# A change to a kernel

A Trainium2 kernel in raw Bass. Each change is traced through the code before it is run; then its result is given, and at the end why.

## The inputs

The reference program's inputs, by name, type and shape:

~~~text
x: float32 [32, 100, 128]
ctx_1024: float32 [32, 1444, 128]
mask_Bx1xSxS2_ik1: int32 [32, 1, 100, 1444]
mask_BxSxS2_ik1: int32 [32, 100, 1444]
mask_B_ik0: int32 [32]
g_xattn: float32 [4]
g_ffn: float32 [4]
L0_xattn_Wq: float32 [128, 128]
L0_xattn_bq: float32 [128]
L0_xattn_Wk: float32 [128, 128]
L0_xattn_bk: float32 [128]
L0_xattn_Wv: float32 [128, 128]
L0_xattn_bv: float32 [128]
L0_xattn_Wo: float32 [128, 128]
L0_xattn_bo: float32 [128]
L0_ffn_router_w: float32 [8, 128]
L0_ffn_rg: float32 [8, 128, 512]
L0_ffn_ru: float32 [8, 128, 512]
L0_ffn_rd: float32 [8, 512, 128]
L0_ffn_sg: float32 [128, 1024]
L0_ffn_su: float32 [128, 1024]
L0_ffn_sd: float32 [1024, 128]
L1_xattn_W_v: float32 [8, 8]
L1_xattn_W_o: float32 [128, 128]
L1_ffn_gw: float32 [128, 32]
L1_ffn_gb: float32 [32]
L1_ffn_w1: float32 [32, 128, 64]
L1_ffn_b1: float32 [32, 64]
L1_ffn_w3: float32 [32, 128, 64]
L1_ffn_b3: float32 [32, 64]
L1_ffn_w2: float32 [32, 64, 128]
L1_ffn_b2: float32 [32, 128]
L1_ffn_sw1: float32 [128, 128]
L1_ffn_sb1: float32 [128]
L1_ffn_sw3: float32 [128, 128]
L1_ffn_sb3: float32 [128]
L1_ffn_sw2: float32 [128, 128]
L1_ffn_sb2: float32 [128]
L2_xattn_Wq: float32 [128, 128]
L2_xattn_bq: float32 [128]
L2_xattn_Wk: float32 [128, 128]
L2_xattn_bk: float32 [128]
L2_xattn_Wv: float32 [128, 128]
L2_xattn_bv: float32 [128]
L2_xattn_ln_gamma: float32 [128]
L2_xattn_ln_beta: float32 [128]
L2_ffn_router_w: float32 [8, 128]
L2_ffn_gate_w: float32 [8, 352, 128]
L2_ffn_up_w: float32 [8, 352, 128]
L2_ffn_down_w: float32 [8, 128, 352]
L3_xattn_Wq: float32 [128, 128]
L3_xattn_Wk: float32 [128, 128]
L3_xattn_Wv: float32 [128, 128]
L3_xattn_Wo: float32 [128, 128]
L3_ffn_W_r: float32 [128, 128]
L3_ffn_W_k: float32 [128, 128]
L3_ffn_W_v: float32 [128, 128]
L3_ffn_mu_r: float32 [128]
L3_ffn_mu_k: float32 [128]
~~~

## The kernel

This version passes the check below. Parts that the changes do not touch are left out, as marked.

~~~python
import numpy as np
from contextlib import ExitStack
import concourse.bass as bass
from concourse import mybir
F32 = mybir.dt.float32
F32R = mybir.dt.float32r
BF16 = mybir.dt.bfloat16
I32 = mybir.dt.int32
ALU = mybir.AluOpType
ACT = mybir.ActivationFunctionType
AX = mybir.AxisListType
B = 32
S = 100
D = 128
# ... lines 15 to 17 left out
GROUPS = 4
HALF = HEADS // 2
KT = -(-KEYS // D)
LAST = KEYS - (KT - 1) * D
# ... lines 22 to 24 left out
BLK = 4
TOK = BLK * S
NBLK = B // BLK
FAR = -1.0e30
def bc(ap, axis, n):
    ap = ap.unsqueeze(axis)
    shape = list(ap.shape)
    shape[axis] = n
    return ap.broadcast_to(shape)
def needed(value):
    return not isinstance(value, int) or value > 0
# ... lines 36 to 39 left out
        self.nc, self.ctx, self.prefix, self.sems = nc, ctx, prefix, []
        ctx.callback(self.clear)
    def sb(self, name, shape, dt=F32):
        return self.ctx.enter_context(self.nc.sbuf_tensor(f"{self.prefix}_{name}", shape, dt))
    def ps(self, name, shape, dt=F32):
        return self.ctx.enter_context(self.nc.psum_tensor(f"{self.prefix}_{name}", shape, dt))
    def sem(self, name):
        self.sems.append(self.nc.alloc_semaphore(f"{self.prefix}_{name}"))
        return self.sems[-1]
# ... lines 49 to 51 left out
            def _(pool):
                self.nc.clear_and_free_semaphores(self.sems)
# ... lines 54 to 84 left out
        st = m.sb("stats", [S, B, 6])
        mean = m.sb("mean", [S, B])
        rstd = m.sb("rstd", [S, B])
        tmp = m.sb("tmp", [S, 4, B])
        xn = m.sb("xn", [S, 2, BLK, D])
        pt = [m.ps(f"pt{i}", [D, TOK]) for i in range(2)]
        dve_step = m.sem("dve_step")
        var_ready = m.sem("var_ready")
        root_ready = m.sem("root_ready")
        xn_ready = m.sem("xn_ready")
        turned = m.sem("turned")
        stored = m.sem("stored")
        block = ctx.enter_context(nc.Block())
# ... lines 98 to 100 left out
            def step(ins):
                steps[0] += 1
                ins.then_inc(dve_step, 1)
                dve.wait_ge(dve_step, steps[0])
# ... lines 105 to 118 left out
        def _(act):
            act.wait_ge(var_ready, 1)
            nc.scalar.activation(tmp[:, 3, :], tmp[:, 0, :], ACT.Sqrt).then_inc(root_ready, 1)
            with act.Fori(0, NBLK // 2) as n:
                for p in range(2):
                    act.wait_ge(turned, n * 2 * BLK + (p + 3) * BLK)
                    nc.scalar.activation(xnT[:, bass.ds((n * 2 + p) * TOK, TOK)], pt[p][:, :],
                                         ACT.Copy).then_inc(stored, 1)
# ... lines 127 to 139 left out
def attention_phase(nc, name, x, xnT, ident, w, dram, scale, gate, mask=None, lens=None):
    with ExitStack() as ctx:
        m = Memory(nc, ctx, name)
        sb, ps, sem = m.sb, m.ps, m.sem
# ... lines 144 to 171 left out
        NP = 4
# ... lines 173 to 206 left out
        weights_in = sem("weights_in")
# ... lines 208 to 222 left out
        dve_step = sem("dve_step")
# ... lines 224 to 229 left out
        block = ctx.enter_context(nc.Block())
# ... lines 231 to 510 left out
            def step(ins):
                steps["at"] += 1
                ins.then_inc(dve_step, 1)
                dve.wait_ge(dve_step, steps["at"])
# ... lines 515 to 673 left out
        def _(pe):
# ... lines 675 to 770 left out
            def concat_turn(b):
                to = ring("concat", b)
                pe.wait_ge(norm_ready, b + 1)
                pe.transpose(to[:, 0:S], concat[:, :], ident[0:S, 0:S]).then_inc(mx_full, 1)
# ... lines 775 to 824 left out
                    if u == V01_AT and b + 1 < B:
                        v_proj("v01", b + 1)
                    if u == V2_AT and b + 1 < B:
                        v_proj("v2", b + 1)
                    if u == K0_AT and b + 2 < B:
                        k_proj("k0", b + 2)
                    if u == K12_AT and b + 2 < B:
                        k_proj("k12", b + 2)
            pv_mm(B - 1, UNITS - 2)
            pv_mm(B - 1, UNITS - 1)
# ... lines 835 to 841 stand in the diff
Y_AT = LAG + 1
def ffn_phase(nc, name, x, ident, w, kind, gate, scratch):
    E = {"capacity": 8, "groups": 32, "first": 8}[kind]
    shared = {"capacity": 8, "groups": 1, "first": 0}[kind]
    routed = {"capacity": 32, "groups": 16, "first": 22}[kind]
    C = shared + routed
    NW = {"capacity": 8, "groups": 16, "first": 22}[kind]
    with ExitStack() as ctx:
        m = Memory(nc, ctx, name)
        sb, ps, sem = m.sb, m.ps, m.sem
        wg_lo, wg_hi = sb("wg_lo", [D, C, D], F32R), sb("wg_hi", [D, C, D], F32R)
        wu_lo, wu_hi = sb("wu_lo", [D, C, D], F32R), sb("wu_hi", [D, C, D], F32R)
        whole = sb("whole", [D, 2, 3, GROUP, D])
        wd_lo, wd_hi = sb("wd_lo", [D, C, D], F32R), sb("wd_hi", [D, C, D], F32R)
        router = sb("router", [D, E])
        before_ = sb("before", [S, S])
        lower = sb("lower", [S, 8, 8])
        rev = sb("rev", [S, E])
        PARTS = [(c, min(C, c + GROUP)) for c in range(0, C, GROUP)]
# ... lines 861 to 873 left out
        st = sb("stats", [S, B, 6])
        mean = sb("mean", [S, B])
        rstd = sb("rstd", [S, B])
        rms = sb("rms", [S, B])
        tmp = sb("tmp", [S, 4, B])
        xn = sb("xn", [S, BLK, D])
        xT = sb("xT", [D, TOK])
        xh, xl = sb("xh", [D, 2, TOK], F32R), sb("xl", [D, 2, TOK], F32R)
        prob = sb("prob", [S, BLK, E])
        expo = sb("expo", [S, BLK, E])
        masked = sb("masked", [S, BLK, E])
        hit = sb("hit", [S, BLK, E])
        key = sb("key", [S, BLK, E])
        chosen = sb("chosen", [S, BLK, E])
        weight = sb("weight", [S, BLK, E])
        col = sb("col", [S, 8, BLK])
        duel = sb("duel", [S, BLK, 8, 8])
        tie = sb("tie", [S, BLK, 8, 8])
        rank = sb("rank", [S, BLK, 8])
        pairs = sb("pairs", [S, BLK * 8, 6])
        group = sb("group", [S, BLK, 8])
        seen = sb("seen", [S, BLK + 1, 8])
        ones = sb("ones", [S, S])
        wT = sb("wT", [E, 2, TOK])
        wb = sb("wb", [D, 2, NW, TOK])
        NH = 4
        gs = sb("gs", [D, 2, TOK])
        hb = sb("hb", [D, NH + C % 2, TOK])
        hh, hl = sb("hh", [D, 2, TOK], F32R), sb("hl", [D, 2, TOK], F32R)
        yT = sb("yT", [D, TOK])
        p_g = [ps(f"g{i}", [D, 512]) for i in range(2)]
        p_u = [ps(f"u{i}", [D, 512]) for i in range(2)]
        p_y = ps("y", [D, 512])
        p_t = ps("t", [D, 512])
        p_r = ps("r", [D, 512])
        p_w = ps("w", [D, 512])
        passed = sem("passed_sp")
        weights_in = sem("weights_in")
        part_in = [sem(f"part_in{i}") for i in range(2)]
        rounded, w_split, xh_ready, xl_ready = sem("rounded"), sem("w_split"), sem("xh_ready"), sem("xl_ready")
        dve_step = sem("dve_step")
        var_ready, root_ready = sem("var_ready"), sem("root_ready")
        xn_ready, xn_turned, xT_ready = sem("xn_ready"), sem("xn_turned"), sem("xT_ready")
        logits_ready, shifted_ready, expo_ready = sem("logits_ready"), sem("shifted_ready"), sem("expo_ready")
        chosen_ready, place_ready, weight_ready = sem("chosen_ready"), sem("place_ready"), sem("weight_ready")
        w_turned, wT_ready, wT_out, wb_in = sem("w_turned"), sem("wT_ready"), sem("wT_out"), sem("wb_in")
        gu_ready, silu_ready, h_ready, hw_ready, down_done = (sem("gu_ready"), sem("silu_ready"), sem("h_ready"),
                                                             sem("hw_ready"), sem("down_done"))
        hh_ready, hl_ready = sem("hh_ready"), sem("hl_ready")
        yT_ready, y_turned, x_done = sem("yT_ready"), sem("y_turned"), sem("x_done")
        block = ctx.enter_context(nc.Block())
# ... lines 925 to 968 left out
            def part_load(p):
                c0, c1 = PARTS[p]
                if needed(3 * (p - 1)):
                    sp.wait_ge(w_split, 3 * (p - 1))
                for k, key_ in enumerate(("wg", "wu", "wd")):
                    sp.dma_start(whole[:, p % 2, k, 0:c1 - c0, :], w[key_][:, c0:c1, :]).then_inc(part_in[p % 2], 16)
# ... lines 975 to 1040 left out
            def round_weights(p):
                act.wait_ge(part_in[p % 2], 48 * (p // 2 + 1))
                c0, c1 = PARTS[p]
                act.activation(wg_hi[:, c0:c1, :], whole[:, p % 2, 0, 0:c1 - c0, :], ACT.Copy).then_inc(rounded, 1)
                act.activation(wu_hi[:, c0:c1, :], whole[:, p % 2, 1, 0:c1 - c0, :], ACT.Copy).then_inc(rounded, 1)
                act.activation(wd_hi[:, c0:c1, :], whole[:, p % 2, 2, 0:c1 - c0, :], ACT.Copy).then_inc(rounded, 1)
# ... lines 1047 to 1054 left out
            def result(n):
                act.wait_ge(down_done, C * num(n) + C)
                if needed(num(n)):
                    act.wait_ge(y_turned, num(n))
                act.activation(yT[:, :], p_y[:, 0:TOK], ACT.Identity, bias=bshared[:, 0:1] if biased else 0.0).then_inc(yT_ready, 1)
            def silu(n, c):
                act.wait_ge(gu_ready, C * num(n) + c + 1)
                if needed(C * num(n) + (c - 1 if c >= 2 else 0)):
                    act.wait_ge(h_ready, C * num(n) + (c - 1 if c >= 2 else 0))
                act.activation(gs[:, c % 2, :], p_g[c % 2][:, 0:TOK], ACT.Silu,
                               bias=bg[:, c:c + 1] if biased else 0.0).then_inc(silu_ready, 1)
# ... lines 1066 to 1090 left out
            def step(ins):
                steps["at"] += 1
                ins.then_inc(dve_step, 1)
                dve.wait_ge(dve_step, steps["loop"] + steps["at"])
# ... lines 1095 to 1207 left out
            def split_weights(p):
                c0, c1 = PARTS[p]
                for k, (low, upper) in enumerate(((wg_lo, wg_hi), (wu_lo, wu_hi), (wd_lo, wd_hi))):
                    dve.wait_ge(rounded, 3 * p + k + 1)
                    nc.vector.tensor_tensor(low[:, c0:c1, :], whole[:, p % 2, k, 0:c1 - c0, :],
                                            upper[:, c0:c1, :].bitcast(F32), ALU.subtract).then_inc(w_split, 1)
# ... lines 1214 to 1227 left out
            def hidden_low(n, c):
                dve.wait_ge(hh_ready, C * num(n) + c + 1)
                nc.vector.tensor_tensor(hl[:, half(n, c), :], hb[:, slot(n, c), :], hh[:, half(n, c), :].bitcast(F32),
                                        ALU.subtract).then_inc(hl_ready, 1)
# ... lines 1232 to 1267 left out
        def _(pe):
            pe.wait_ge(weights_in, LOADED)
            def prepare(n, part):
                if part == 0:
                    for j in range(BLK):
                        pe.wait_ge(xn_ready, BLK * num(n) + j + 1)
                        ins = pe.transpose(p_t[:, j * S:(j + 1) * S], xn[:, j, :], ident[0:S, 0:S])
                    ins.then_inc(xn_turned, 1)
                if part == 1:
                    pe.wait_ge(xT_ready, num(n) + 1)
# ... lines 1278 to 1282 left out
                    ins.then_inc(logits_ready, 1)
                if part == 2 and kind == "capacity":
                    pe.wait_ge(chosen_ready, num(n) + 1)
                    place = p_r[0:S, 256:256 + BLK * E]
                    pe.matmul(place, before_[:, :], chosen[:, :, :].rearrange("p b e -> p (b e)"), start=True, stop=False)
                    pe.matmul(place, ones[:, :], seen[:, 0:BLK, :].rearrange("p b e -> p (b e)"), start=False,
                              stop=True).then_inc(place_ready, 1)
# ... lines 1290 to 1298 left out
            def product(out_, hi, lo, upper, lower_, start=True, stop=True):
                pe.matmul(out_, lo, upper, start=start, stop=False)
                pe.matmul(out_, hi, lower_, start=False, stop=False)
                return pe.matmul(out_, hi, upper, start=False, stop=stop)
            def gate_up(n, c):
                if c == 0:
                    pe.wait_ge(xl_ready, num(n) + 1)
                if opening(n) and c % GROUP == 0:
                    pe.wait_ge(w_split, 3 * (c // GROUP) + 3)
                before = C * num(n) + (c - 1 if c >= 2 else 0)
                if needed(before):
                    pe.wait_ge(silu_ready, before)
                product(p_g[c % 2][:, 0:TOK], wg_hi[:, c, :], wg_lo[:, c, :], xh[:, par(n), :], xl[:, par(n), :])
                if needed(before):
                    pe.wait_ge(h_ready, before)
                product(p_u[c % 2][:, 0:TOK], wu_hi[:, c, :], wu_lo[:, c, :], xh[:, par(n), :], xl[:, par(n), :]).then_inc(gu_ready, 1)
            def down(n, c):
                if c == 0:
                    if needed(num(n)):
                        pe.wait_ge(yT_ready, num(n))
                if c == 1 and biased:
                    pe.matmul(p_y[:, 0:TOK], bd[:, :], wT[:, par(n), :], start=False, stop=False)
                pe.wait_ge(hl_ready, C * num(n) + c + 1)
                product(p_y[:, 0:TOK], wd_hi[:, c, :], wd_lo[:, c, :], hh[:, half(n, c), :], hl[:, half(n, c), :],
                        start=(c == 0), stop=(c == C - 1)).then_inc(down_done, 1)
            def y_turn(n, last):
                pe.wait_ge(yT_ready, num(n) + 1)
                pe.wait_ge(wT_ready, num(n) + (1 if last else 2))
                for j in range(BLK):
                    ins = pe.transpose(p_w[0:S, j * D:(j + 1) * D], yT[:, j * S:(j + 1) * S], ident[:, :])
                ins.then_inc(y_turned, 1)
            def iteration(n, more):
                for c in range(C):
# ... lines 1332 to 1334 left out
                        prepare(nxt(n, 1), AT["pe"].index(c))
                    gate_up(n, c)
                    if c >= LAG or not opening(n):
                        down(*earlier(n, c, LAG))
                if not more:
                    for c in range(C - LAG, C):
                        down(n, c)
                    y_turn(n, True)
            def prologue(n):
# ... lines 1344 to 1349 stand in the diff
        m = Memory(nc, ctx, name)
        sb, ps, sem = m.sb, m.ps, m.sem
        wq, wkT, wv = sb("wq", [D, D]), sb("wkT", [D, D]), sb("wv", [D, D])
        bq, bk, bv = sb("bq", [D, 1]), sb("bk", [D, 1]), sb("bv", [S, D])
        gamma, beta = sb("gamma", [S, D]), sb("beta", [S, D])
        loads = [(wq[:, :], w["wq"]), (wkT[:, :], w["wkT"]), (wv[:, :], w["wv"]), (bq[:, :], w["bq"]), (bk[:, :], w["bk"]),
                 (bv[:, :], w["bv"].partition_broadcast(S)), (gamma[:, :], w["gamma"].partition_broadcast(S)),
                 (beta[:, :], w["beta"].partition_broadcast(S))]
        LOADED = 16 * len(loads)
        ctxT = sb("ctxT", [D, 2, KEYS])
# ... lines 1360 to 1375 left out
        st = sb("stats", [S, B, 6])
        mean, rstd, tmp = sb("mean", [S, B]), sb("rstd", [S, B]), sb("tmp", [S, 4, B])
        p_s = [ps(f"scores{i}", [S, 512]) for i in range(NCH)]
        p_t = [ps(f"turned{i}", [D, 512]) for i in range(2)]
# ... lines 1380 to 1383 left out
        weights_in = sem("weights_in")
# ... lines 1385 to 1390 left out
        turned, turned_out, pv_done, oT_ready = sem("turned"), sem("turned_out"), sem("pv_done"), sem("oT_ready")
        wv_done, con_ready, dve_step = sem("wv_done"), sem("con_ready"), sem("dve_step")
        var_ready, root_ready = sem("var_ready"), sem("root_ready")
        normed, scaled, shifted = sem("normed"), sem("scaled"), sem("shifted")
        block = ctx.enter_context(nc.Block())
# ... lines 1396 to 1406 left out
        def _(sp):
            for dst, src in loads:
                sp.dma_start(dst, src).then_inc(weights_in, 16)
# ... lines 1410 to 1500 left out
            def step(ins):
                steps["at"] += 1
                ins.then_inc(dve_step, 1)
                dve.wait_ge(dve_step, steps["loop"] + steps["at"])
# ... lines 1505 to 1662 left out
def channel_mix_phase(nc, name, x, xnT, ident, w, gate):
    with ExitStack() as ctx:
        m = Memory(nc, ctx, name)
        sb, ps, sem = m.sb, m.ps, m.sem
# ... lines 1667 to 1677 left out
        p_y = [ps(f"y{i}", [S, 512]) for i in range(2)]
        weights_in = sem("weights_in")
        rest_ready, old_ready, mix_ready = sem("rest_ready"), sem("old_ready"), sem("mix_ready")
        rk_done, gate_ready, pos_ready, act_ready = sem("rk_done"), sem("gate_ready"), sem("pos_ready"), sem("act_ready")
        v_done, y_ready, turned, x_done, zeroed = sem("v_done"), sem("y_ready"), sem("turned"), sem("x_done"), sem("zeroed")
        block = ctx.enter_context(nc.Block())
# ... lines 1684 to 1692 left out
        def _(sp):
            for dst, src in loads:
                sp.dma_start(dst, src).then_inc(weights_in, 16)
        @block.gpsimd
        def _(pool):
            pool.memset(old[:, :, :, :, 0:1], 0.0).then_inc(zeroed, 1)
            pool.wait_ge(weights_in, 16 * len(loads))
            pool.tensor_scalar(rest[:, :], mu[:, :], -1.0, 1.0, ALU.mult, ALU.add).then_inc(rest_ready, 1)
# ... lines 1701 to 1738 left out
            def product(n):
                dve.wait_ge(gate_ready, num(n) + 1)
                dve.wait_ge(v_done, num(n) + 1)
                if needed(num(n) - 1):
                    dve.wait_ge(turned, num(n) - 1)
                nc.vector.tensor_tensor(y[:, par(n), :], p_v[par(n)][:, 0:TOK], gated[:, par(n), :], ALU.mult).then_inc(y_ready, 1)
# ... lines 1745 to 1764 left out
        def _(pe):
# ... lines 1766 to 1772 left out
            def value(n):
# ... lines 1774 to 1776 left out
                pe.matmul(p_v[par(n)][:, 0:TOK], wv[:, :], pos[:, par(n), :], start=True, stop=True).then_inc(v_done, 1)
            def turn(n):
                pe.wait_ge(y_ready, num(n) + 1)
                if needed(num(n) - 1):
                    pe.wait_ge(x_done, num(n) - 1)
                for j in range(BLK):
                    ins = pe.transpose(p_y[par(n)][:, j * D:(j + 1) * D], y[:, par(n), j * S:(j + 1) * S], ident[:, :])
                ins.then_inc(turned, 1)
            pe.wait_ge(weights_in, 16 * len(loads))
# ... lines 1786 to 1800 left out
def setup_phase(nc, A, x, ident, gates):
    with ExitStack() as ctx:
# ... lines 1803 to 1806 left out
        block = ctx.enter_context(nc.Block())
        @block.sync
        def _(sp):
            sp.dma_start(x[:, :, :], A["x"]).then_inc(loaded, 16)
            sp.dma_start(ident[:, :], A["ident"]).then_inc(loaded, 16)
            sp.dma_start(g[:, :], A["gates"].partition_broadcast(D)).then_inc(loaded, 16)
            sp.wait_ge(loaded, 48)
        @block.scalar
        def _(act):
            act.wait_ge(loaded, 48)
            nc.scalar.activation(gates[:, :], g[:, :], ACT.Tanh).then_inc(done, 1)
def store_phase(nc, x, out):
    with ExitStack() as ctx:
        stored = ctx.enter_context(nc.semaphore("x_stored"))
        block = ctx.enter_context(nc.Block())
        @block.sync
        def _(sp):
            sp.dma_start(out, x[:, :, :]).then_inc(stored, 16)
            sp.wait_ge(stored, 16)
def flamingo_kernel(nc, A, out):
    with ExitStack() as ctx:
        x = ctx.enter_context(nc.sbuf_tensor("x_res", [S, B, D], F32))
        ident = ctx.enter_context(nc.sbuf_tensor("ident", [D, D], F32))
        gates = ctx.enter_context(nc.sbuf_tensor("gates", [D, 8], F32))
        setup_phase(nc, A, x, ident, gates)
        dram = {"ctxT": A["ctxT"]}
        with nc.sbuf_tensor("xnT_a0", [D, B * S], F32) as xnT:
            layernorm_transposed(nc, "ln_a0", x, xnT, ident)
            w = {k: A["a0_" + k] for k in ("wq", "wk", "wv", "wo", "bq", "bk", "bv", "bo")} | {"blk": A["blk"]}
            attention_phase(nc, "a0", x, xnT, ident, w, dram, DK ** -0.5, gates[0:S, 0:1])
        scratch = [nc.dram_tensor(f"weights_by_token{i}", [32, TOK], F32, kind="Internal").ap() for i in range(2)]
        def ffn(name, kind, layer):
            keys = ("wg", "wu", "wd", "router") + (("bg", "bu", "bd", "bshared", "brouter") if kind == "groups" else ())
# ... lines 1840 to 1846 stand in the diff
            attention_phase(nc, "a1", x, xnT, ident, w, dram, D ** -0.5, gates[0:S, 1:2], mask=(A["mask1"], A["mask1T"]))
        ffn("f1", "groups", 1)
        with nc.sbuf_tensor("xnT_a2", [D, B * S], F32) as xnT:
            layernorm_transposed(nc, "ln_a2", x, xnT, ident)
            w = {k: A["a2_" + k] for k in ("wq", "wkT", "wv", "bq", "bk", "bv", "gamma", "beta")}
            wide_attention_phase(nc, "a2", x, xnT, ident, w, dram | {"mask2": A["mask2"], "ctxn": A["ctxn"]}, gates[0:S, 2:3])
        ffn("f2", "first", 2)
        with nc.sbuf_tensor("xnT_a3", [D, B * S], F32) as xnT:
            layernorm_transposed(nc, "ln_a3", x, xnT, ident)
            w = {k: A["a3_" + k] for k in ("wq", "wk", "wv", "wo")} | {k: A[k] for k in ("blk", "keyno", "iota")}
            attention_phase(nc, "a3", x, xnT, ident, w, dram, DK ** -0.5, gates[0:S, 3:4], lens=A["lens"])
        with nc.sbuf_tensor("xnT_f3", [D, B * S], F32) as xnT:
# ... lines 1859 to 1862 left out
def host_layout(np, inp):
# ... lines 1864 to 1869 left out
    rows = np.arange(D)
    L["blk"] = np.concatenate([(rows[:, None] % 32 // DK == np.arange(4)), (rows[:, None] % 16 == np.arange(HEADS))],
                              axis=1).astype(np.float32)
# ... lines 1873 to 1894 left out
    def first(w):
        return w.reshape(D, -1, D)
# ... lines 1897 to 1937 left out
~~~

## The check

Each version is built for the chip and then run in the instruction-level simulator with its race detector on. The run must end, and the outputs must be finite and agree with the reference within bounds. A version can fail by a data race, a semaphore race, a deadlock, NaN or inf, wrong values, a read of memory that it has not written, or a refusal by the build. The simulator fills memory that was never written with NaN and refuses most reads of bytes that still belong to an earlier tile.

## Change 1, to the kernel above

~~~diff
--- before.py
+++ after.py
@@ -835,7 +835,6 @@
             out_turn(B - 1)
             concat_turn(B - 1)
             out_proj(B - 1)
-CAPACITY = int(1.25 * B * S / 8)
 GROUP = 2
 SPLIT_LAG = 2
 LAG = 3
@@ -1344,6 +1343,535 @@
                 for part in range(4):
                     prepare(n, part)
             all_blocks(pe, prologue, iteration)
+CAPACITY = int(1.25 * B * S / 8)
+SLOT = CAPACITY // 4
+ROW = 132
+FULL = 1 << 20
+QUARTERS = 4
+QB = B // QUARTERS
+def dispatched_ffn_phase(nc, name, x, ident, w, gate, rows_by_slot, rows_by_token):
+    E = 8
+    SHARED, OWN = 8, 4
+    PART = 2
+    AHEAD = 3
+    SPLIT_LAG, DOWN_LAG, Y_LAG, TURN_LAG = 2, 3, 4, 5
+    dense = SHARED * NBLK
+    TILES = dense + OWN * E
+    RINGS = SHARED + OWN * AHEAD
+    LOADS = 2
+    U32 = mybir.dt.uint32
+    with ExitStack() as ctx:
+        m = Memory(nc, ctx, name)
+        sb, ps, sem = m.sb, m.ps, m.sem
+        wg_lo, wg_hi = sb("wg_lo", [D, RINGS, D], F32R), sb("wg_hi", [D, RINGS, D], F32R)
+        wu_lo, wu_hi = sb("wu_lo", [D, RINGS, D], F32R), sb("wu_hi", [D, RINGS, D], F32R)
+        wd_lo, wd_hi = sb("wd_lo", [D, RINGS, D], F32R), sb("wd_hi", [D, RINGS, D], F32R)
+        whole = sb("whole", [D, 2, 3, PART, D])
+        router = sb("router", [D, E])
+        before_ = sb("before", [S, S])
+        lower = sb("lower", [S, 8, 8])
+        st = sb("stats", [S, B, 6])
+        mean = sb("mean", [S, B])
+        rstd = sb("rstd", [S, B])
+        rms = sb("rms", [S, B])
+        tmp = sb("tmp", [S, 4, B])
+        rows = sb("rows", [S, B * 2 * ROW])
+        sent = rows[:, :].rearrange("p (b k r) -> p b k r", b=B, k=2)
+        back = rows[:, 0:2 * B * D].rearrange("p (k r) -> p k r", k=2)
+        xT = sb("xT", [D, 2, TOK])
+        xh, xl = sb("xh", [D, NBLK, TOK], F32R), sb("xl", [D, NBLK, TOK], F32R)
+        prob = sb("prob", [S, QB, E])
+        expo = sb("expo", [S, QB, E])
+        col = sb("col", [S, 3, QB])
+        duel = sb("duel", [S, QB, E, E])
+        tie = sb("tie", [S, QB, E, E])
+        rank = sb("rank", [S, QB, E])
+        pick = sb("pick", [S, 2, QB, E])
+        picked = sb("picked", [S, 2, QB, E])
+        chosen = sb("chosen", [S, QB, E])
+        carry = sb("carry", [S, E])
+        count = sb("count", [S, E])
+        limit = sb("limit", [S, E])
+        late = sb("late", [S, QB, E])
+        place = sb("place", [S, QB, E])
+        slot_f = sb("slot_f", [S, 2, QB])
+        slots = sb("slots", [S, QUARTERS, 2, QB], U32)
+        pair = sb("pair", [S, 2, QB])
+        ones = sb("ones", [S, S])
+        blank = sb("blank", [SLOT, ROW])
+        zero = sb("zero", [S, D])
+        got = sb("got", [SLOT, 3, 4, ROW])
+        gh, gl = sb("gh", [D, 2, CAPACITY], F32R), sb("gl", [D, 2, CAPACITY], F32R)
+        NH = 4
+        gs = sb("gs", [D, 2, CAPACITY])
+        hb = sb("hb", [D, NH, CAPACITY])
+        hh, hl = sb("hh", [D, 2, CAPACITY], F32R), sb("hl", [D, 2, CAPACITY], F32R)
+        yT = sb("yT", [D, CAPACITY])
+        yg = sb("yg", [SLOT, 2, 4, D])
+        p_g = [ps(f"g{i}", [D, 512]) for i in range(2)]
+        p_u = [ps(f"u{i}", [D, 512]) for i in range(2)]
+        p_y = ps("y", [D, 512])
+        p_t = ps("t", [D, 512])
+        p_r = ps("r", [S, 512])
+        p_w = ps("w", [D, 512])
+        weights_in = sem("weights_in")
+        part_in = [sem(f"part_in{i}") for i in range(2)]
+        blank_made, inited = sem("blank_made"), sem("inited")
+        consts_made = sem("consts_made")
+        rounded, w_split = sem("rounded"), sem("w_split")
+        dve_step = sem("dve_step")
+        var_ready, root_ready = sem("var_ready"), sem("root_ready")
+        xn_ready, copied, turned = sem("xn_ready"), sem("copied"), sem("turned")
+        xT_ready, xh_ready, xl_ready = sem("xT_ready"), sem("xh_ready"), sem("xl_ready")
+        logits_ready, shifted_ready, expo_ready = sem("logits_ready"), sem("shifted_ready"), sem("expo_ready")
+        chosen_ready, place_ready, slots_ready = sem("chosen_ready"), sem("place_ready"), sem("slots_ready")
+        sent_in = sem("sent_in")
+        got_in = [sem(f"got_in{i}") for i in range(3)]
+        gu_ready, silu_ready, h_ready, down_done = sem("gu_ready"), sem("silu_ready"), sem("h_ready"), sem("down_done")
+        hh_ready, hl_ready = sem("hh_ready"), sem("hl_ready")
+        yT_ready, y_turned, y_done = sem("yT_ready"), sem("y_turned"), sem("y_done")
+        put = [sem(f"put{i}") for i in range(3)]
+        back_in = [sem(f"back_in{i}") for i in range(QUARTERS)]
+        block = ctx.enter_context(nc.Block())
+        groups = NBLK + E
+        def group(g):
+            return g // SHARED if g < dense else NBLK + (g - dense) // OWN
+        def width(mth):
+            return TOK if mth < NBLK else CAPACITY
+        def final(mth):
+            return SHARED * (mth + 1) - 1 if mth < NBLK else dense + OWN * (mth - NBLK + 1) - 1
+        def first(g):
+            return g % SHARED == 0 if g < dense else (g - dense) % OWN == 0
+        def weights_of(g):
+            if g < dense:
+                return g % SHARED
+            return SHARED + (g - dense) % (OWN * AHEAD)
+        def ended(g):
+            if 0 <= g < TILES and final(group(g)) == g:
+                return group(g)
+            return None
+        shared_parts = SHARED // PART
+        PARTS = (SHARED + OWN * E) // PART
+        def part_home(p):
+            if p < shared_parts:
+                return PART * p
+            return SHARED + PART * ((p - shared_parts) % (OWN * AHEAD // PART))
+        def part_of(g):
+            if g < SHARED:
+                return g // PART if g % PART == 0 else None
+            if g >= dense and (g - dense) % PART == 0:
+                return shared_parts + (g - dense) // PART
+            return None
+        per = OWN // PART
+        part_at = {}
+        for p in range(1, shared_parts):
+            part_at[PART * (p - 1)] = p
+        for p in range(shared_parts, PARTS):
+            e, half = divmod(p - shared_parts, per)
+            if e < AHEAD:
+                part_at[dense // 2 + 4 * (p - shared_parts)] = p
+            else:
+                part_at[dense + OWN * (e - 2) + 2 + 2 * half] = p
+        def x_splits(mth):
+            if mth < NBLK:
+                return xh[:, mth, :], xl[:, mth, :]
+            return gh[:, mth % 2, :], gl[:, mth % 2, :]
+        turn_at = {dense: NBLK}
+        for e in range(1, E):
+            turn_at[dense + OWN * (e - 1) + 1] = NBLK + e
+        split_at = {dense: NBLK}
+        low_at = {dense: NBLK}
+        for e in range(1, E):
+            split_at[dense + OWN * (e - 1) + 2] = NBLK + e
+            low_at[dense + OWN * (e - 1) + 3] = NBLK + e
+        xn_at, logits_at = {}, {}
+        for n in range(2, NBLK):
+            at = SHARED * (n // 2 - 1) + 4 * (n % 2)
+            xn_at[at] = n
+            turn_at[at + 1] = n
+            split_at[at + 2] = n
+            logits_at[at + 3] = n
+            low_at[at + 3] = n
+        rank_at, expo_at, choose_at, place_at, slots_at = {}, {}, {}, {}, {}
+        for q in range(QUARTERS):
+            rank_at[SHARED * q + 1] = q
+            expo_at[SHARED * q + 2] = q
+            choose_at[SHARED * q + 3] = q
+            place_at[SHARED * q + 6] = q
+            slots_at[SHARED * (q + 1)] = q
+        @block.sync
+        def _(sp):
+            def part_load(p):
+                if needed(3 * (p - 1)):
+                    sp.wait_ge(w_split, 3 * (p - 1))
+                for k, key in enumerate(("wg", "wu", "wd")):
+                    sp.dma_start(whole[:, p % 2, k, :, :], w[key][:, PART * p:PART * (p + 1), :]).then_inc(part_in[p % 2], 16)
+            sp.dma_start(router[:, :], w["router"]).then_inc(weights_in, 16)
+            part_load(0)
+            part_load(1)
+            sp.dma_start(before_[:, :], w["before"]).then_inc(weights_in, 16)
+            sp.dma_start(lower[:, :, :], w["lower"].partition_broadcast(S)).then_inc(weights_in, 16)
+            sp.wait_ge(blank_made, 1)
+            sp.dma_start(rows_by_slot.rearrange("(a p) r -> p a r", p=SLOT), bc(blank[:, :], 1, 4 * E)).then_inc(inited, 16)
+            sp.wait_ge(blank_made, 2)
+            for k in range(2):
+                sp.dma_start(rows_by_token[k].rearrange("(s b) d -> s b d", b=B), bc(zero[:, :], 1, B)).then_inc(inited, 16)
+            for p in range(2, shared_parts + per * AHEAD):
+                part_load(p)
+            def slots_load(e):
+                if e >= 3:
+                    sp.wait_ge(put[e % 3], 64 * (e // 3))
+                sp.dma_start(got[:, e % 3, :, :],
+                             rows_by_slot[e * CAPACITY:(e + 1) * CAPACITY].rearrange("(j p) r -> p j r", p=SLOT)
+                             ).then_inc(got_in[e % 3], 16)
+            sp.wait_ge(sent_in, 16 * 2 * B)
+            for e in range(3):
+                slots_load(e)
+            for e in range(AHEAD, E):
+                for half in range(per):
+                    part_load(shared_parts + per * e + half)
+                slots_load(e)
+            for i in range(3):
+                sp.wait_ge(put[i], 64 * len(range(i, E, 3)))
+            for q in range(QUARTERS):
+                for k in range(2):
+                    sp.dma_start(back[:, k, q * QB * D:(q + 1) * QB * D],
+                                 rows_by_token[k].rearrange("(s b) d -> s (b d)", b=B)[:, q * QB * D:(q + 1) * QB * D]
+                                 ).then_inc(back_in[q], 16)
+            for q in range(QUARTERS):
+                sp.wait_ge(back_in[q], 32)
+        @block.gpsimd
+        def _(pool):
+            pool.memset(blank[:, 0:D + 1], 0.0).then_inc(consts_made, 1)
+            pool.memset(blank[:, D + 1:ROW].bitcast(U32), FULL).then_inc(consts_made, 1)
+            pool.wait_ge(consts_made, 2)
+            pool.sem_inc(blank_made, 1)
+            pool.memset(zero[:, :], 0.0).then_inc(blank_made, 1)
+            pool.iota(limit[:, :], [[CAPACITY, E]], base=CAPACITY, channel_multiplier=0,
+                      allow_small_or_imprecise_dtypes=True).then_inc(consts_made, 1)
+            pool.iota(carry[:, :], [[CAPACITY // S, E]], base=0, channel_multiplier=0,
+                      allow_small_or_imprecise_dtypes=True).then_inc(consts_made, 1)
+            pool.memset(ones[:, :], 1.0).then_inc(consts_made, 1)
+            for k in range(2):
+                pool.iota(sent[:, :, k, D + 1:ROW].bitcast(U32), [[1, B], [0, ROW - D - 1]], base=B * S * k,
+                          channel_multiplier=B).then_inc(consts_made, 1)
+            pool.wait_ge(consts_made, 7)
+            pool.wait_ge(inited, 48)
+            for q in range(QUARTERS):
+                pool.wait_ge(copied, 2 * q + 2)
+                pool.wait_ge(slots_ready, q + 1)
+                for k in range(2):
+                    for j in range(QB):
+                        pool.indirect_dma_start(rows_by_slot, bass.IndirectOffsetOnAxis(ap=slots[:, q, k, j:j + 1], axis=0),
+                                                sent[:, q * QB + j, k, :], None, bounds_check=E * CAPACITY - 1,
+                                                oob_is_err=False).then_inc(sent_in, 16)
+            for e in range(E):
+                pool.wait_ge(y_done, NBLK + e + 1)
+                for j in range(4):
+                    pool.indirect_dma_start(rows_by_token.rearrange("k t d -> (k t) d"),
+                                            bass.IndirectOffsetOnAxis(ap=got[:, e % 3, j, D + 1:D + 2].bitcast(U32), axis=0),
+                                            yg[:, e % 2, j, :], None, bounds_check=2 * B * S - 1,
+                                            oob_is_err=False).then_inc(put[e % 3], 16)
+        @block.scalar
+        def _(act):
+            act.wait_ge(var_ready, 1)
+            act.activation(tmp[:, 3, :], tmp[:, 0, :], ACT.Sqrt).then_inc(root_ready, 1)
+            act.wait_ge(var_ready, 2)
+            act.activation(tmp[:, 3, :], tmp[:, 0, :], ACT.Sqrt).then_inc(root_ready, 1)
+            def split_x(mth):
+                act.wait_ge(turned, mth + 1)
+                if mth < NBLK:
+                    if mth >= 2:
+                        act.wait_ge(logits_ready, mth - 1)
+                        act.wait_ge(xl_ready, mth - 1)
+                    act.activation(xT[:, mth % 2, :], p_t[:, 0:TOK], ACT.Copy).then_inc(xT_ready, 1)
+                elif mth >= NBLK + 2:
+                    act.wait_ge(gu_ready, final(mth - 2) + 1)
+                act.activation(x_splits(mth)[0], p_t[:, 0:width(mth)], ACT.Copy).then_inc(xh_ready, 1)
+            def copy_rows(n):
+                act.wait_ge(xn_ready, BLK * (n + 1))
+                act.activation(sent[:, BLK * n:BLK * (n + 1), 1, 0:D], sent[:, BLK * n:BLK * (n + 1), 0, 0:D],
+                               ACT.Copy).then_inc(copied, 1)
+            def exponent(q):
+                act.wait_ge(shifted_ready, q + 1)
+                act.activation(expo[:, :, :], prob[:, :, :], ACT.Exp).then_inc(expo_ready, 1)
+            def round_weights(p):
+                act.wait_ge(part_in[p % 2], 48 * (p // 2 + 1))
+                e = (p - shared_parts) // per
+                if e >= AHEAD:
+                    act.wait_ge(down_done, dense + OWN * (e - AHEAD) + PART * ((p - shared_parts) % per + 1))
+                at = part_home(p)
+                act.activation(wg_hi[:, at:at + PART, :], whole[:, p % 2, 0, :, :], ACT.Copy).then_inc(rounded, 1)
+                act.activation(wu_hi[:, at:at + PART, :], whole[:, p % 2, 1, :, :], ACT.Copy).then_inc(rounded, 1)
+                act.activation(wd_hi[:, at:at + PART, :], whole[:, p % 2, 2, :, :], ACT.Copy).then_inc(rounded, 1)
+            def round_hidden(g):
+                n = width(group(g))
+                act.wait_ge(h_ready, g + 1)
+                if needed(g - 1):
+                    act.wait_ge(down_done, g - 1)
+                act.activation(hh[:, g % 2, 0:n], hb[:, g % NH, 0:n], ACT.Copy).then_inc(hh_ready, 1)
+            def result(mth):
+                act.wait_ge(down_done, final(mth) + 1)
+                if needed(mth):
+                    act.wait_ge(y_turned, mth)
+                act.activation(yT[:, 0:width(mth)], p_y[:, 0:width(mth)], ACT.Copy).then_inc(yT_ready, 1)
+            def silu(g):
+                n = width(group(g))
+                act.wait_ge(gu_ready, g + 1)
+                if needed(g - 1):
+                    act.wait_ge(h_ready, g - 1)
+                act.activation(gs[:, g % 2, 0:n], p_g[g % 2][:, 0:n], ACT.Silu).then_inc(silu_ready, 1)
+            split_x(0)
+            round_weights(0)
+            split_x(1)
+            copy_rows(0)
+            copy_rows(1)
+            for g in range(TILES):
+                if g in split_at:
+                    split_x(split_at[g])
+                    if split_at[g] < NBLK:
+                        copy_rows(split_at[g])
+                if g in expo_at:
+                    exponent(expo_at[g])
+                if g in part_at:
+                    round_weights(part_at[g])
+                if g >= SPLIT_LAG:
+                    round_hidden(g - SPLIT_LAG)
+                if ended(g - Y_LAG) is not None:
+                    result(ended(g - Y_LAG))
+                silu(g)
+            for g in range(TILES - SPLIT_LAG, TILES):
+                round_hidden(g)
+            result(groups - 1)
+        @block.vector
+        def _(dve):
+            steps = {"at": 0}
+            def mark(ins):
+                steps["at"] += 1
+                ins.then_inc(dve_step, 1)
+            def step(ins):
+                mark(ins)
+                dve.wait_ge(dve_step, steps["at"])
+            for b in range(B):
+                mark(nc.vector.bn_stats(st[:, b, :], x[:, b, :]))
+            dve.wait_ge(dve_step, B)
+            rstd_steps(nc, dve, step, st, mean[:, :], rstd[:, :], tmp, var_ready, root_ready, 1e-5)
+            eps = 1.1920929e-07
+            t, v = tmp[:, 1, :], tmp[:, 0, :]
+            step(nc.vector.tensor_scalar(t, v, -1e-5, None, ALU.add))
+            step(nc.vector.tensor_tensor(t, t, rstd[:, :], ALU.mult))
+            step(nc.vector.tensor_tensor(t, t, rstd[:, :], ALU.mult))
+            nc.vector.tensor_scalar(v, t, eps, None, ALU.add).then_inc(var_ready, 1)
+            def normalise(n):
+                for j in range(BLK):
+                    b = n * BLK + j
+                    nc.vector.tensor_scalar(sent[:, b, 0, 0:D], x[:, b, :], mean[:, b:b + 1], rstd[:, b:b + 1],
+                                            ALU.subtract, ALU.mult).then_inc(xn_ready, 1)
+            normalise(0)
+            normalise(1)
+            dve.wait_ge(root_ready, 2)
+            step(nc.vector.reciprocal(rms[:, :], tmp[:, 3, :]))
+            step(nc.vector.tensor_tensor(t, rms[:, :], rms[:, :], ALU.mult))
+            step(nc.vector.tensor_tensor(t, t, v, ALU.mult))
+            step(nc.vector.tensor_scalar(t, t, -0.5, 1.5, ALU.mult, ALU.add))
+            step(nc.vector.tensor_tensor(rms[:, :], rms[:, :], t, ALU.mult))
+            def low_x(mth):
+                dve.wait_ge(xh_ready, mth + 1)
+                hi, lo = x_splits(mth)
+                src = xT[:, mth % 2, :] if mth < NBLK else p_t[:, 0:CAPACITY]
+                nc.vector.tensor_tensor(lo, src, hi.bitcast(F32), ALU.subtract).then_inc(xl_ready, 1)
+            def softmax_start(q):
+                dve.wait_ge(logits_ready, 2 * q + 2)
+                logits = p_r[:, q * QB * E:(q + 1) * QB * E].rearrange("p (b e) -> p b e", b=QB)
+                step(nc.vector.tensor_tensor(prob[:, :, :], logits, bc(rms[:, q * QB:(q + 1) * QB], 2, E), ALU.mult))
+                step(nc.vector.tensor_reduce(col[:, 0, :], prob[:, :, :], AX.X, ALU.max))
+                nc.vector.tensor_tensor(prob[:, :, :], prob[:, :, :], bc(col[:, 0, :], 2, E),
+                                        ALU.subtract).then_inc(shifted_ready, 1)
+            def choose(q):
+                dve.wait_ge(expo_ready, q + 1)
+                step(nc.vector.tensor_reduce(col[:, 1, :], expo[:, :, :], AX.X, ALU.add))
+                step(nc.vector.reciprocal(col[:, 2, :], col[:, 1, :]))
+                step(nc.vector.tensor_tensor(prob[:, :, :], expo[:, :, :], bc(col[:, 2, :], 2, E), ALU.mult))
+                mine, others = bc(prob[:, :, :], 3, E), bc(prob[:, :, :], 2, E)
+                mark(nc.vector.tensor_tensor(duel[:, :, :, :], others, mine, ALU.is_gt))
+                step(nc.vector.tensor_tensor(tie[:, :, :, :], others, mine, ALU.is_equal))
+                step(nc.vector.tensor_tensor(tie[:, :, :, :], tie[:, :, :, :], bc(lower[:, :, :], 1, QB), ALU.mult))
+                step(nc.vector.tensor_tensor(duel[:, :, :, :], duel[:, :, :, :], tie[:, :, :, :], ALU.add))
+                step(nc.vector.tensor_reduce(rank[:, :, :], duel[:, :, :, :], AX.X, ALU.add))
+                if q > 0:
+                    dve.wait_ge(place_ready, q)
+                nc.vector.tensor_scalar(chosen[:, :, :], rank[:, :, :], 2.0, None, ALU.is_lt).then_inc(chosen_ready, 1)
+                for k in range(2):
+                    mark(nc.vector.tensor_scalar(pick[:, k, :, :], rank[:, :, :], float(k), None, ALU.is_equal))
+                dve.wait_ge(dve_step, steps["at"])
+            def slots_of(q):
+                dve.wait_ge(place_ready, q + 1)
+                dve.wait_ge(logits_ready, min(NBLK, 2 * q + 4))
+                at = p_r[:, 256 + q * QB * E:256 + (q + 1) * QB * E].rearrange("p (b e) -> p b e", b=QB)
+                mark(nc.vector.tensor_reduce(count[:, :], chosen[:, :, :].rearrange("p b e -> p e b"), AX.X, ALU.add))
+                step(nc.vector.tensor_tensor(late[:, :, :], at, bc(limit[:, :], 1, QB), ALU.is_ge))
+                mark(nc.vector.tensor_tensor(carry[:, :], carry[:, :], count[:, :], ALU.add))
+                step(nc.vector.scalar_tensor_tensor(place[:, :, :], late[:, :, :], float(FULL), at, ALU.mult, ALU.add))
+                step(nc.vector.tensor_tensor(picked[:, :, :, :], pick[:, :, :, :], bc(place[:, :, :], 1, 2), ALU.mult))
+                step(nc.vector.tensor_reduce(slot_f[:, :, :], picked[:, :, :, :], AX.X, ALU.add))
+                mark(nc.vector.tensor_copy(slots[:, q, :, :], slot_f[:, :, :]))
+                step(nc.vector.tensor_tensor(picked[:, :, :, :], pick[:, :, :, :], bc(prob[:, :, :], 1, 2), ALU.mult))
+                step(nc.vector.tensor_reduce(pair[:, :, :], picked[:, :, :, :], AX.X, ALU.add))
+                step(nc.vector.tensor_tensor(col[:, 1, :], pair[:, 0, :], pair[:, 1, :], ALU.add))
+                step(nc.vector.reciprocal(col[:, 2, :], col[:, 1, :]))
+                nc.vector.tensor_tensor(sent[:, q * QB:(q + 1) * QB, :, D].rearrange("p b k -> p k b"), pair[:, :, :],
+                                        bc(col[:, 2, :], 1, 2), ALU.mult).then_inc(slots_ready, 1)
+            def split_weights(p):
+                at = part_home(p)
+                for k, (low, upper) in enumerate(((wg_lo, wg_hi), (wu_lo, wu_hi), (wd_lo, wd_hi))):
+                    dve.wait_ge(rounded, 3 * p + k + 1)
+                    nc.vector.tensor_tensor(low[:, at:at + PART, :], whole[:, p % 2, k, :, :],
+                                            upper[:, at:at + PART, :].bitcast(F32), ALU.subtract).then_inc(w_split, 1)
+            def hidden(g):
+                n = width(group(g))
+                dve.wait_ge(silu_ready, g + 1)
+                if needed(g - NH + 1):
+                    dve.wait_ge(hl_ready, g - NH + 1)
+                nc.vector.tensor_tensor(hb[:, g % NH, 0:n], p_u[g % 2][:, 0:n], gs[:, g % 2, 0:n], ALU.mult).then_inc(h_ready, 1)
+            def hidden_low(g):
+                n = width(group(g))
+                dve.wait_ge(hh_ready, g + 1)
+                nc.vector.tensor_tensor(hl[:, g % 2, 0:n], hb[:, g % NH, 0:n], hh[:, g % 2, 0:n].bitcast(F32),
+                                        ALU.subtract).then_inc(hl_ready, 1)
+            def finish(mth):
+                dve.wait_ge(y_turned, mth + 1)
+                if mth < NBLK:
+                    at = x[:, BLK * mth:BLK * (mth + 1), :].rearrange("p b d -> p (b d)")
+                    nc.vector.scalar_tensor_tensor(at, p_w[0:S, :], gate, at, ALU.mult, ALU.add).then_inc(y_done, 1)
+                    return
+                e = mth - NBLK
+                if e >= 2:
+                    dve.wait_ge(put[(e - 2) % 3], 64 * ((e - 2) // 3 + 1))
+                nc.vector.tensor_tensor(yg[:, e % 2, :, :], p_w[0:SLOT, :].rearrange("p (j d) -> p j d", j=4),
+                                        got[:, e % 3, :, D:D + 1].broadcast_to([SLOT, 4, D]), ALU.mult).then_inc(y_done, 1)
+            low_x(0)
+            split_weights(0)
+            low_x(1)
+            dve.wait_ge(weights_in, 48)
+            dve.wait_ge(consts_made, 7)
+            for g in range(TILES):
+                if g in xn_at:
+                    normalise(xn_at[g])
+                if g in low_at:
+                    low_x(low_at[g])
+                if g in slots_at:
+                    slots_of(slots_at[g])
+                if g in rank_at:
+                    softmax_start(rank_at[g])
+                if g in choose_at:
+                    choose(choose_at[g])
+                if g in part_at:
+                    split_weights(part_at[g])
+                if g >= SPLIT_LAG:
+                    hidden_low(g - SPLIT_LAG)
+                hidden(g)
+                if ended(g - TURN_LAG) is not None:
+                    finish(ended(g - TURN_LAG))
+            for g in range(TILES - SPLIT_LAG, TILES):
+                hidden_low(g)
+            finish(groups - 1)
+            for q in range(QUARTERS):
+                dve.wait_ge(back_in[q], 32)
+                at = x[:, q * QB:(q + 1) * QB, :].rearrange("p b d -> p (b d)")
+                for k in range(2):
+                    step(nc.vector.scalar_tensor_tensor(at, back[:, k, q * QB * D:(q + 1) * QB * D], gate, at, ALU.mult, ALU.add))
+        @block.tensor
+        def _(pe):
+            def turn(mth):
+                if needed(mth):
+                    pe.wait_ge(xh_ready, mth)
+                if mth > NBLK:
+                    pe.wait_ge(xl_ready, mth)
+                if mth < NBLK:
+                    for j in range(BLK):
+                        pe.wait_ge(xn_ready, BLK * mth + j + 1)
+                        ins = pe.transpose(p_t[:, j * S:(j + 1) * S], sent[:, BLK * mth + j, 0, 0:D], ident[0:S, 0:S])
+                else:
+                    e = mth - NBLK
+                    pe.wait_ge(got_in[e % 3], 16 * (e // 3 + 1))
+                    for j in range(4):
+                        ins = pe.transpose(p_t[:, j * SLOT:(j + 1) * SLOT], got[:, e % 3, j, 0:D], ident[0:SLOT, 0:SLOT])
+                ins.then_inc(turned, 1)
+            def logits(n):
+                pe.wait_ge(xT_ready, n + 1)
+                if n >= 2:
+                    pe.wait_ge(shifted_ready, n // 2)
+                if n >= 4:
+                    pe.wait_ge(slots_ready, n // 2 - 1)
+                for j in range(BLK):
+                    ins = pe.matmul(p_r[:, (n * BLK + j) * E:(n * BLK + j + 1) * E], xT[:, n % 2, j * S:(j + 1) * S], router[:, :],
+                                    start=True, stop=True)
+                ins.then_inc(logits_ready, 1)
+            def place_of(q):
+                pe.wait_ge(chosen_ready, q + 1)
+                base = 256 + q * QB * E
+                pe.matmul(p_r[:, base:base + QB * E], before_[:, :], chosen[:, :, :].rearrange("p b e -> p (b e)"),
+                          start=True, stop=False)
+                for j in range(1, QB):
+                    pe.matmul(p_r[:, base + j * E:base + QB * E], ones[:, :],
+                              chosen[:, 0:QB - j, :].rearrange("p b e -> p (b e)"), start=False, stop=False)
+                pe.matmul(p_r[:, base:base + QB * E].rearrange("p (b e) -> p b e", b=QB), ones[:, :],
+                          bc(carry[:, :], 1, QB), start=False, stop=True).then_inc(place_ready, 1)
+            def product(out_, hi, lo, upper, lower_, start=True, stop=True):
+                pe.matmul(out_, lo, upper, start=start, stop=False)
+                pe.matmul(out_, hi, lower_, start=False, stop=False)
+                return pe.matmul(out_, hi, upper, start=False, stop=stop)
+            def gate_up(g):
+                mth, at = group(g), weights_of(g)
+                n = width(mth)
+                up, low = x_splits(mth)
+                if first(g):
+                    pe.wait_ge(xl_ready, mth + 1)
+                if part_of(g) is not None:
+                    pe.wait_ge(w_split, 3 * part_of(g) + 3)
+                if needed(g - 1):
+                    pe.wait_ge(silu_ready, g - 1)
+                product(p_g[g % 2][:, 0:n], wg_hi[:, at, :], wg_lo[:, at, :], up, low)
+                if needed(g - 1):
+                    pe.wait_ge(h_ready, g - 1)
+                product(p_u[g % 2][:, 0:n], wu_hi[:, at, :], wu_lo[:, at, :], up, low).then_inc(gu_ready, 1)
+            def down(g):
+                mth, at = group(g), weights_of(g)
+                n = width(mth)
+                if first(g) and needed(mth):
+                    pe.wait_ge(yT_ready, mth)
+                pe.wait_ge(hl_ready, g + 1)
+                product(p_y[:, 0:n], wd_hi[:, at, :], wd_lo[:, at, :], hh[:, g % 2, 0:n], hl[:, g % 2, 0:n],
+                        start=first(g), stop=(final(mth) == g)).then_inc(down_done, 1)
+            def y_turn(mth):
+                pe.wait_ge(yT_ready, mth + 1)
+                if needed(mth):
+                    pe.wait_ge(y_done, mth)
+                n = S if mth < NBLK else SLOT
+                for j in range(4):
+                    ins = pe.transpose(p_w[0:n, j * D:(j + 1) * D], yT[:, j * n:(j + 1) * n], ident[:, :])
+                ins.then_inc(y_turned, 1)
+            turn(0)
+            turn(1)
+            pe.wait_ge(weights_in, 48)
+            logits(0)
+            logits(1)
+            pe.wait_ge(consts_made, 7)
+            for g in range(TILES):
+                if ended(g - TURN_LAG) is not None:
+                    y_turn(ended(g - TURN_LAG))
+                if g in turn_at:
+                    turn(turn_at[g])
+                if g in logits_at:
+                    logits(logits_at[g])
+                if g in place_at:
+                    place_of(place_at[g])
+                gate_up(g)
+                if g >= DOWN_LAG:
+                    down(g - DOWN_LAG)
+            for g in range(TILES - DOWN_LAG, TILES):
+                down(g)
+            y_turn(groups - 1)
 def wide_attention_phase(nc, name, x, xnT, ident, w, dram, gate):
     SCALE = D ** -0.5
     with ExitStack() as ctx:
@@ -1840,7 +2368,10 @@
             w = {k: A[f"{name}_{k}"] for k in keys} | {k: A[k] for k in ("before", "lower", "rev" + ("32" if kind == "groups" else "8"))}
             w["rev"] = w["rev32" if kind == "groups" else "rev8"]
             ffn_phase(nc, name, x, ident, w, kind, gates[0:S, 4 + layer:5 + layer], scratch)
-        ffn("f0", "capacity", 0)
+        rows_by_slot = nc.dram_tensor("rows_by_slot", [8 * CAPACITY, ROW], F32, kind="Internal").ap()
+        rows_by_token = nc.dram_tensor("rows_by_token", [2, B * S, D], F32, kind="Internal").ap()
+        w = {k: A[f"f0_{k}"] for k in ("wg", "wu", "wd", "router")} | {k: A[k] for k in ("before", "lower")}
+        dispatched_ffn_phase(nc, "f0", x, ident, w, gates[0:S, 4:5], rows_by_slot, rows_by_token)
         with nc.sbuf_tensor("xnT_a1", [D, B * S], F32) as xnT:
             layernorm_transposed(nc, "ln_a1", x, xnT, ident)
             w = {k: A["a1_" + k] for k in ("wq", "wk", "wv", "wo")} | {"blk": A["blk"]}
~~~

### Trace

1. The diff in order.
   - Hunk 1 removes `CAPACITY` from above `GROUP`.
   - Hunk 2 defines `CAPACITY` (500), `SLOT` (125), `ROW` (132), `FULL` and `dispatched_ffn_phase`. The phase has its own SBUF tensors, eight PSUM tensors and its semaphores. SP loads, Pool does constants and scatters, Act and DVE split and route, and PE does matmuls.
   - Hunk 3 replaces `ffn("f0", ...)` with two DRAM tensors and the new phase.

2. Names and space. `CAPACITY` stays a module global.
   - The six weight rings take 6 × 20 × 512 = 61440 B; `whole` 6144, `rows` 33792, `xh`/`xl` 25600, `xT` 3200.
   - `gh`/`gl`, `hb` and `hh`/`hl` take 8000 each, `gs` 4000, `yT` 2000, `yg` 4096, `got` 6336.
   - The small tensors bring the phase to about 181.6 kB. With `x`, `ident` and `gates` it is about 198.6 kB against about 212,800 B.
   - PSUM is 2+2+1+1+1+1 = 8 banks.

3. Constants. `consts_made` gets 2 from the blank memsets, then `limit`, `carry`, `ones` and two iotas: 7, as awaited. Pool waits for 2 before `sem_inc(blank_made, 1)`, so the trailing increment stands for completed memsets. The `zero` memset makes it 2, and Pool waits `inited` 48 = 16 + 32 before any scatter. Both DRAM tensors are therefore filled before use.

4. Weights. Does `whole` get overwritten early? `part_load(p)` waits `w_split` 3(p−1): p=2 needs 3 (part 0 split), p=9 needs 24, p=19 needs 54. `split_weights` follows `rounded`, so both readers have finished. Ring reuse: part 10 (expert 3) is rounded at g=70 after `down_done` 66, so tiles 64 and 65 are finished. PE issues down(65) at g=68. Part 19 goes at g=88, before its tile 94. No overwrite remains.

5. Can SP's order block? `slots_load(3)` waits `put[0]` 64, which needs finish(8) at DVE g=72. Parts 10 and 11 (g=70, 72) were loaded before it; part 12 is needed at 74. PE's turn(11) at 73 waits `got_in[0]` 32, and gate_up(72) is already issued, so DVE can reach finish(8). Last trip: `slots_load(7)` waits `put[1]` 128, from finish(12) at g=88; parts 18 and 19 are loaded earlier and turn(15) is at 89. The margin is one tile, but there is no cycle.

6. Bank `p_r` is shared by logits (columns 0–255) and places (256–511). Can PE write while DVE reads? The Trainium skill's PSUM page says different engines must be kept apart by bank, not address.
   - softmax_start(0) reads after logits 0 and 1; logits(2) waits `shifted_ready` 1.
   - place_of(0) waits `chosen_ready` 1. slots_of(0) waits `place_ready` 1 and `logits_ready` 4, so logits(3), behind the place matmuls, is complete. logits(4) waits `shifted_ready` 2 and `slots_ready` 1.
   - Middle: slots_of(1) waits 6; logits(6) waits `shifted_ready` 3 and `slots_ready` 2.
   - Last: slots_of(3) waits `place_ready` 4, with 8 logits done and no later PE write.
   Each read lies in a closed gap.

7. Do `start=True` flags damage a sum? The first place matmul covers all 64 columns, and the following matmuls of its group are issued without a logits matmul between. Later starts clear only bits, as that page states, so finished data stays.

8. Place arithmetic. `carry` starts at 5e; `ones` over 100 partitions gives 500e. For j=1..7 the shifted matmuls add the counts of earlier b. `limit` is 500(e+1); a late slot is at least 2^20, above bound 3999, and is dropped. `carry` is updated only after `place_ready`, and the next place group waits a later `chosen_ready`. `chosen` is rewritten only after `place_ready` q.

9. Scatter operands. `sent` columns 0:D at k=0 come from DVE, at k=1 from `copy_rows`; column D from slots_of; columns D+1: from iota, p·32+b+3200k. Pool waits `copied` 2q+2, `slots_ready` q+1 and 7 constants. `sent_in` reaches 64 × 16 = 1024, the awaited value. The index matches `"(s b) d"`. Valid indices are unique within each DMA; unfilled rows carry `FULL` and are dropped, leaving zeros in `rows_by_token`.

10. `p_t` and the x splits. turn(mth) waits `xh_ready` mth, and above 8 also `xl_ready` mth, since `low_x` then reads `p_t`. turn(8) needs only `xh_ready`, because low_x(7) reads `xT`. At g=64 turn, split and low run in that order before gate_up(64), which waits `xl_ready` 9. `gh` slot 0 is rewritten by split_x(10) only after `gu_ready` 68. `xT` reuse waits both `logits_ready` and `xl_ready`.

11. Hidden ring and `p_y`. hidden(g) waits `hl_ready` g−3, freeing slot g%4; round_hidden waits `down_done` g−1. The first down of group m waits `yT_ready` m: for m=1, down(8) sits at PE g=11, and Act's result(0) is at g=11 after down(7) from g=10. y_turn(0) is at g=12, with finish(0) behind it. The closing calls complete `groups` = 16 groups. No cycle appears.

12. `got` and `yg` reuse. finish(e) waits `put[(e-2)%3]`; slots_load(e) waits its own ring's total. PE and DVE readers of `got` precede `y_done` and so the scatters. The totals at the end are 192, 192, 128, matching 3, 3, 2 experts.

13. `back` aliases `rows`, 8192 of 8448 elements. Its loads come after all `put` waits, hence after every PE, Act and Pool read of `sent`. The final adds into `x` wait `back_in` 32; that chain runs through the last `y_done`, so earlier `x` writes are complete, and `step` separates the two k adds.

14. Operands. No DVE instruction has two PSUM tensors: `late` and `place` read `at` with SBUF, `finish` reads `p_w` with SBUF. Pool touches no PSUM. No cast occurs in a DMA. Matmul widths of 500 fit one bank. `p_w[0:125]` is read only where the 125-row transposes wrote.

15. `tmp` reuse. The second Sqrt waits `var_ready` 2, and DVE waits `root_ready` 2 before reading. The body of `rstd_steps` is left out, so its increments rest on the unseen lines.

16. Forecast: no fault was found. The riskiest access is DVE's read of `p_r` in slots_of beside PE's logits, closed by `dve.wait_ge(logits_ready, min(NBLK, 2 * q + 4))` with PE's `slots_ready` wait. Residual risk lies in the detector's view of indirect writes and in the weighting rule of the replaced path, which is not printed.

Verdict before the run: it passes the check (chance of passing: 77 in 100).

### Result

The version deadlocked.

~~~text
DeadlockException: Deadlock detected!
simulate(): machine quiescent with 6 timeline(s) still parked — deadlock:
  Core 0: PE waits for ACT, ACT waits for PE.
  The program has branches, so an instruction said to be still to come may never run.
  Core 0: PE is stuck at I-23815 (EventSemaphore, just before kernel.py:1852): f0_yT_ready (Sem133) is 15 and must be >= 16. ACT I-21322 (Activation, kernel.py:1617) would add 1, but ACT is stuck at it.
  Core 0: ACT is stuck at I-21322 (Activation, kernel.py:1617): f0_y_turned (Sem134) is 14 and must be >= 15. PE I-23819 (Matmult, kernel.py:1852) would add 1, but comes 4 instructions after I-23815, where PE is stuck.
  Core 0: SP is stuck at I-20195 (EventSemaphore, just before kernel.py:1538): f0_put0 (Sem136) is 128 and must be >= 192. PL I-20503 (DMACopy, kernel.py:1571) would add 16, but comes 1 instruction after I-20502, where PL is stuck; 3 more instructions would add to it.
  Core 0: DVE is stuck at I-22290 (EventSemaphore, just before kernel.py:1750): f0_y_turned (Sem134) is 14 and must be >= 16. PE I-23819 (Matmult, kernel.py:1852) would add 1, but comes 4 instructions after I-23815, where PE is stuck.
  Core 0: PL is stuck at I-20502 (RegisterMove, just before kernel.py:1571): f0_y_done (Sem135) is 14 and must be >= 15. DVE I-22291 (TensorTensor, kernel.py:1750) would add 1, but comes 1 instruction after I-22290, where DVE is stuck.
~~~

## Trying a fix

PE waits for `f0_yT_ready` 16 while ACT, which would add it, waits for `f0_y_turned` 15, now 14. PE skipped a group. `TILES` is 96, so `ended(g - TURN_LAG)` with a lag of 5 tests tiles up to 90. Group 14 ends at tile 91 and is due at g=96, outside the loop; the tail calls only `y_turn(groups - 1)`, group 15. `result(14)`, with `Y_LAG` 4, still runs at g=95. DVE has the same slip: its wait for `y_turned` 16 belongs to `finish(15)`, and `finish(14)` never occurs, which leaves Pool at `y_done` 14 and SP at `put0` 128. Step 11 assumed that the closing calls complete 16 groups. Both tails must supply group 14 before group 15; this keeps the lag, and with it the loop order.

~~~diff
--- before.py
+++ after.py
@@ -1775,4 +1775,5 @@
             for g in range(TILES - SPLIT_LAG, TILES):
                 hidden_low(g)
+            finish(groups - 2)
             finish(groups - 1)
             for q in range(QUARTERS):
@@ -1872,4 +1873,5 @@
             for g in range(TILES - DOWN_LAG, TILES):
                 down(g)
+            y_turn(groups - 2)
             y_turn(groups - 1)
 def wide_attention_phase(nc, name, x, xnT, ident, w, dram, gate):
~~~

`y_turn(14)` finds `yT_ready` 15 and `y_done` 14, and raises `y_turned` to 15, which frees `result(15)`. `finish(14)` needs `put[1]` 128, reached after expert 4's scatters, and its increment frees both `y_turn(15)` and Pool. All 16 groups are then counted, and `put[0]` reaches 192. The tail downs do not depend on these calls. The remaining risk is what the deadlock hid: the final loads into `back`, the adds into `x`, and the routed values. Chance of passing: 86 in 100.

The patched version passed the check.

The passing run bears out the forecast: the phase ends, and the final adds and the routed values agree with the reference. The patch cures the fault by adding the missing calls, and changes no line inside the loops. "Both tails must supply group 14" holds while `TURN_LAG` stays 5: by the code, `TURN_LAG` 4 would reach tile 91 at g = 95. That was not run, nor was either hunk alone, nor the patched version on a chip.

## Why change 1 failed

The deciding rule comes from the code: a wait never ends when the increment that it lacks can come only after that same wait has passed. A chip would hang too; the Trainium skill's page on debugging hangs names unsatisfiable semaphore waits as a cause.

Before the change, `ffn_phase` closed its last block with `down(n, c)` for the last `LAG` tiles and one `y_turn(n, True)`. For kind `"capacity"` a block there has `C` = 8 + 32 = 40 tiles, so one closing call was enough; the calls for the earlier blocks are in left-out lines. The new phase ends with groups of only `OWN` = 4 tiles.

The trace in hindsight. Step 11 went wrong. It says "The closing calls complete `groups` = 16 groups", assuming that the loops had handled groups 0 to 14. It worked through the first groups' trips by hand and never the last, so its "No cycle appears" is false for the last two groups. Setting `final(14)` plus `TURN_LAG` against the last g would have shown the gap. The unequal lags were printed together: `SPLIT_LAG, DOWN_LAG, Y_LAG, TURN_LAG = 2, 3, 4, 5`, and `OWN` = 4 puts `final(14)` only four tiles before the last.

Step 12's totals "192, 192, 128" match the counts that SP awaits, but the increments were not traced: the scatters of experts 6 and 7 wait for `y_done` 15 and 16, which never come in the failing version. Step 13's chain "through the last `y_done`" relied on the same missing increments. The orders of step 5 recount correctly, `slots_load(7)` included, but its margin says nothing about the tail. In the patched version those totals are reached.

To carry over. In a software-pipelined loop whose stages lag by different amounts, list for each engine which groups the loop handles up to and including its last trip and which the closing calls add. A lag longer than the last group's tile count leaves more than one group to close.
